# Row-maximum split of the attention units spread over the next unit's score pieces, with the prologue item order, the Vector engine's chain and the last batch adapted

A Trainium2 kernel in raw Bass, reviewed for correctness before it was run.

## The reference

~~~python
import numpy as np
import jax
import jax.numpy as jnp
def _softmax(x, axis=-1):
    return jax.nn.softmax(x, axis=axis)
def _gelu(x):
    return jax.nn.gelu(x, approximate=True)
def _silu(x):
    return jax.nn.silu(x)
def _sigmoid(x):
    return jax.nn.sigmoid(x)
def _layernorm(x, axis=-1, eps=1e-05):
    m = jnp.mean(x, axis=axis, keepdims=True)
    v = jnp.var(x, axis=axis, keepdims=True)
    return (x - m) / jnp.sqrt(v + eps)
def _scatter_add(tgt, idx, src, axis=0):
    return tgt.at[idx].add(src)
def _segment_sum(src, seg, n):
    return jax.ops.segment_sum(src, seg, n)
kernel_name = 'mk_hybrid_d1_jaxref_r8_e5d653'
def setup_inputs(seed: int=0):
    np.random.seed(seed)
    _w = jnp.asarray
    def _L0_attn_a_setup():
        import jax, jax.numpy as jnp
        import numpy as np
        D_MODEL = 128
        N_HEADS = 16
        D_HEAD = D_MODEL // N_HEADS
        M_SLOPE = 0.5
        BATCH = 2
        SEQ = 256
        def _alibi_bias(n_heads, seq_len, m, dtype):
            slopes = m ** jnp.arange(n_heads, dtype=dtype)
            pos = jnp.arange(seq_len, dtype=dtype)
            dist = jnp.abs(pos[:, None] - pos[None, :])
            return -dist[None, :, :] * slopes[:, None, None]
        key = jax.random.key(seed)
        k1, k2, k3 = jax.random.split(key, 3)
        x = jax.random.normal(k1, (BATCH, SEQ, D_MODEL), dtype=jnp.float32)
        qkv_w = jax.random.normal(k2, (3 * D_MODEL, D_MODEL), dtype=jnp.float32) * (1.0 / np.sqrt(D_MODEL))
        qkv_b = jnp.zeros((3 * D_MODEL,), dtype=jnp.float32)
        out_w = jax.random.normal(k3, (D_MODEL, D_MODEL), dtype=jnp.float32) * (1.0 / np.sqrt(D_MODEL))
        out_b = jnp.zeros((D_MODEL,), dtype=jnp.float32)
        return {'x': x, 'qkv_w': qkv_w, 'qkv_b': qkv_b, 'out_w': out_w, 'out_b': out_b}
    _L0_attn_a_in = _L0_attn_a_setup()
    def _L0_attn_b_setup():
        import jax, jax.numpy as jnp
        import numpy as np
        import math
        B, T, C = (2, 256, 128)
        H, L = (16, 64)
        DH = C // H
        DHE = DH // 2
        THETA = 10000.0
        def _rope_cache(t, dim):
            inv_freq = 1.0 / THETA ** (jnp.arange(0, dim, 2, dtype=jnp.float32) / dim)
            freqs = jnp.arange(t, dtype=jnp.float32)[:, None] * inv_freq[None, :]
            emb = jnp.concatenate((freqs, freqs), axis=-1)
            return (jnp.cos(emb), jnp.sin(emb))
        def _apply_rope(x, cos, sin):
            x1 = x[..., 0::2]
            x2 = x[..., 1::2]
            rot = jnp.stack((-x2, x1), axis=-1).reshape(x.shape)
            return x * cos[None, None] + rot * sin[None, None]
        key = jax.random.key(seed)
        ks = jax.random.split(key, 10)
        s = 0.02
        return {'x': jax.random.normal(ks[0], (B, T, C), jnp.float32), 'Wq_down': jax.random.normal(ks[1], (C, H * L), jnp.float32) * s, 'Wk_down': jax.random.normal(ks[2], (C, H * L), jnp.float32) * s, 'Wv_down': jax.random.normal(ks[3], (C, H * L), jnp.float32) * s, 'Wq_up_c': jax.random.normal(ks[4], (L, DHE), jnp.float32) * s, 'Wq_up_e': jax.random.normal(ks[5], (L, DHE), jnp.float32) * s, 'Wk_up_c': jax.random.normal(ks[6], (L, DHE), jnp.float32) * s, 'Wk_up_e': jax.random.normal(ks[7], (L, DHE), jnp.float32) * s, 'Wv_up': jax.random.normal(ks[8], (L, DH), jnp.float32) * s, 'Wc': jax.random.normal(ks[9], (C, C), jnp.float32) * s}
    _L0_attn_b_in = _L0_attn_b_setup()
    def _L0_ffn_setup():
        import jax, jax.numpy as jnp
        import numpy as np
        D_MODEL = 128
        EXPANSION = 4
        D_HIDDEN = D_MODEL * EXPANSION
        NUM_STAGES = int(np.log2(D_HIDDEN))
        def butterfly(y, weights, dim):
            lead = y.shape[:-1]
            for stage in range(weights.shape[0]):
                s = 2 ** stage
                nb = dim // (2 * s)
                yr = y.reshape(*lead, nb, 2, s)
                a = yr[..., 0, :]
                b = yr[..., 1, :]
                w = weights[stage].reshape(nb, s, 2, 2)
                na = w[..., 0, 0] * a + w[..., 0, 1] * b
                nb2 = w[..., 1, 0] * a + w[..., 1, 1] * b
                y = jnp.stack([na, nb2], axis=-2).reshape(*lead, dim)
            return y
        key = jax.random.key(seed)
        ks = jax.random.split(key, 6)
        B, S = (4, 256)
        x = jax.random.normal(ks[0], (B, S, D_MODEL), jnp.float32)
        W_exp = jax.random.normal(ks[1], (D_MODEL, D_HIDDEN), jnp.float32) * 0.02
        b_exp = jnp.zeros((D_HIDDEN,), jnp.float32)
        up_weights = jax.random.normal(ks[2], (NUM_STAGES, D_HIDDEN // 2, 2, 2), jnp.float32) * 0.02
        up_bias = jnp.zeros((D_HIDDEN,), jnp.float32)
        down_weights = jax.random.normal(ks[3], (NUM_STAGES, D_HIDDEN // 2, 2, 2), jnp.float32) * 0.02
        W_con = jax.random.normal(ks[4], (D_HIDDEN, D_MODEL), jnp.float32) * 0.02
        b_con = jnp.zeros((D_MODEL,), jnp.float32)
        down_bias = jnp.zeros((D_MODEL,), jnp.float32)
        return dict(x=x, W_exp=W_exp, b_exp=b_exp, up_weights=up_weights, up_bias=up_bias, down_weights=down_weights, W_con=W_con, b_con=b_con, down_bias=down_bias)
    _L0_ffn_in = _L0_ffn_setup()
    _d = {'L0_attn_a_x': _L0_attn_a_in['x'], 'L0_attn_a_qkv_w': _L0_attn_a_in['qkv_w'], 'L0_attn_a_qkv_b': _L0_attn_a_in['qkv_b'], 'L0_attn_a_out_w': _L0_attn_a_in['out_w'], 'L0_attn_a_out_b': _L0_attn_a_in['out_b'], 'L0_attn_b_Wq_down': _L0_attn_b_in['Wq_down'], 'L0_attn_b_Wk_down': _L0_attn_b_in['Wk_down'], 'L0_attn_b_Wv_down': _L0_attn_b_in['Wv_down'], 'L0_attn_b_Wq_up_c': _L0_attn_b_in['Wq_up_c'], 'L0_attn_b_Wq_up_e': _L0_attn_b_in['Wq_up_e'], 'L0_attn_b_Wk_up_c': _L0_attn_b_in['Wk_up_c'], 'L0_attn_b_Wk_up_e': _L0_attn_b_in['Wk_up_e'], 'L0_attn_b_Wv_up': _L0_attn_b_in['Wv_up'], 'L0_attn_b_Wc': _L0_attn_b_in['Wc'], 'L0_ffn_W_exp': _L0_ffn_in['W_exp'], 'L0_ffn_b_exp': _L0_ffn_in['b_exp'], 'L0_ffn_up_weights': _L0_ffn_in['up_weights'], 'L0_ffn_up_bias': _L0_ffn_in['up_bias'], 'L0_ffn_down_weights': _L0_ffn_in['down_weights'], 'L0_ffn_W_con': _L0_ffn_in['W_con'], 'L0_ffn_b_con': _L0_ffn_in['b_con'], 'L0_ffn_down_bias': _L0_ffn_in['down_bias']}
    _x0 = _d['L0_attn_a_x']
    _d['L0_attn_a_x'] = jax.random.normal(jax.random.fold_in(jax.random.key(seed), 1), (4, 1024, 128), dtype=_x0.dtype)
    del _x0
    return _d
def reference(L0_attn_a_x, L0_attn_a_qkv_w, L0_attn_a_qkv_b, L0_attn_a_out_w, L0_attn_a_out_b, L0_attn_b_Wq_down, L0_attn_b_Wk_down, L0_attn_b_Wv_down, L0_attn_b_Wq_up_c, L0_attn_b_Wq_up_e, L0_attn_b_Wk_up_c, L0_attn_b_Wk_up_e, L0_attn_b_Wv_up, L0_attn_b_Wc, L0_ffn_W_exp, L0_ffn_b_exp, L0_ffn_up_weights, L0_ffn_up_bias, L0_ffn_down_weights, L0_ffn_W_con, L0_ffn_b_con, L0_ffn_down_bias):
    def _L0_attn_a_ref(x, qkv_w, qkv_b, out_w, out_b):
        import jax, jax.numpy as jnp
        import numpy as np
        D_MODEL = 128
        N_HEADS = 16
        D_HEAD = D_MODEL // N_HEADS
        M_SLOPE = 0.5
        BATCH = 2
        SEQ = 256
        def _alibi_bias(n_heads, seq_len, m, dtype):
            slopes = m ** jnp.arange(n_heads, dtype=dtype)
            pos = jnp.arange(seq_len, dtype=dtype)
            dist = jnp.abs(pos[:, None] - pos[None, :])
            return -dist[None, :, :] * slopes[:, None, None]
        batch, seq_len, d_model = x.shape
        qkv = x @ qkv_w.T + qkv_b
        qkv = qkv.reshape(batch, seq_len, N_HEADS, 3 * D_HEAD).transpose(0, 2, 1, 3)
        q, k, v = jnp.split(qkv, 3, axis=-1)
        scale = jnp.sqrt(jnp.asarray(D_HEAD, dtype=x.dtype))
        scores = jnp.einsum('bhid,bhjd->bhij', q, k) / scale
        scores = scores + _alibi_bias(N_HEADS, seq_len, M_SLOPE, x.dtype)[None]
        attn = jax.nn.softmax(scores, axis=-1)
        out = jnp.einsum('bhij,bhjd->bhid', attn, v)
        out = out.transpose(0, 2, 1, 3).reshape(batch, seq_len, d_model)
        return out @ out_w.T + out_b
    def _L0_attn_b_ref(x, Wq_down, Wk_down, Wv_down, Wq_up_c, Wq_up_e, Wk_up_c, Wk_up_e, Wv_up, Wc):
        import jax, jax.numpy as jnp
        import numpy as np
        import math
        B, T, C = (2, 256, 128)
        H, L = (16, 64)
        DH = C // H
        DHE = DH // 2
        THETA = 10000.0
        def _rope_cache(t, dim):
            inv_freq = 1.0 / THETA ** (jnp.arange(0, dim, 2, dtype=jnp.float32) / dim)
            freqs = jnp.arange(t, dtype=jnp.float32)[:, None] * inv_freq[None, :]
            emb = jnp.concatenate((freqs, freqs), axis=-1)
            return (jnp.cos(emb), jnp.sin(emb))
        def _apply_rope(x, cos, sin):
            x1 = x[..., 0::2]
            x2 = x[..., 1::2]
            rot = jnp.stack((-x2, x1), axis=-1).reshape(x.shape)
            return x * cos[None, None] + rot * sin[None, None]
        b, t, c = x.shape
        q_lat = (x @ Wq_down).reshape(b, t, H, L)
        k_lat = (x @ Wk_down).reshape(b, t, H, L)
        v_lat = (x @ Wv_down).reshape(b, t, H, L)
        q_c = jnp.einsum('bthl,ld->bhtd', q_lat, Wq_up_c)
        q_e = jnp.einsum('bthl,ld->bhtd', q_lat, Wq_up_e)
        k_c = jnp.einsum('bthl,ld->bhtd', k_lat, Wk_up_c)
        k_e = jnp.einsum('bthl,ld->bhtd', k_lat, Wk_up_e)
        v = jnp.einsum('bthl,ld->bhtd', v_lat, Wv_up)
        cos, sin = _rope_cache(t, DHE)
        q = jnp.concatenate([q_c, _apply_rope(q_e, cos, sin)], axis=-1)
        k = jnp.concatenate([k_c, _apply_rope(k_e, cos, sin)], axis=-1)
        scale = 1.0 / math.sqrt(DH)
        scores = jnp.einsum('bhqd,bhkd->bhqk', q, k) * scale
        causal = jnp.tril(jnp.ones((t, t), dtype=bool))
        scores = jnp.where(causal[None, None], scores, -jnp.inf)
        att = jax.nn.softmax(scores, axis=-1)
        y = jnp.einsum('bhqk,bhkd->bhqd', att, v)
        y = y.transpose(0, 2, 1, 3).reshape(b, t, c)
        return y @ Wc
    def _L0_ffn_ref(x, W_exp, b_exp, up_weights, up_bias, down_weights, W_con, b_con, down_bias):
        import jax, jax.numpy as jnp
        import numpy as np
        D_MODEL = 128
        EXPANSION = 4
        D_HIDDEN = D_MODEL * EXPANSION
        NUM_STAGES = int(np.log2(D_HIDDEN))
        def butterfly(y, weights, dim):
            lead = y.shape[:-1]
            for stage in range(weights.shape[0]):
                s = 2 ** stage
                nb = dim // (2 * s)
                yr = y.reshape(*lead, nb, 2, s)
                a = yr[..., 0, :]
                b = yr[..., 1, :]
                w = weights[stage].reshape(nb, s, 2, 2)
                na = w[..., 0, 0] * a + w[..., 0, 1] * b
                nb2 = w[..., 1, 0] * a + w[..., 1, 1] * b
                y = jnp.stack([na, nb2], axis=-2).reshape(*lead, dim)
            return y
        h = jnp.einsum('bsd,dh->bsh', x, W_exp) + b_exp
        h = butterfly(h, up_weights, D_HIDDEN)
        h = jax.nn.gelu(h + up_bias, approximate=False)
        h = butterfly(h, down_weights, D_HIDDEN)
        y = jnp.einsum('bsh,hd->bsd', h, W_con) + b_con
        return y + down_bias
    x = L0_attn_a_x
    x = x + _L0_attn_a_ref(_layernorm(x, axis=-1), L0_attn_a_qkv_w, L0_attn_a_qkv_b, L0_attn_a_out_w, L0_attn_a_out_b)
    x = x + _L0_ffn_ref(_layernorm(x, axis=-1), L0_ffn_W_exp, L0_ffn_b_exp, L0_ffn_up_weights, L0_ffn_up_bias, L0_ffn_down_weights, L0_ffn_W_con, L0_ffn_b_con, L0_ffn_down_bias)
    x = x + _L0_attn_b_ref(_layernorm(x, axis=-1), L0_attn_b_Wq_down, L0_attn_b_Wk_down, L0_attn_b_Wv_down, L0_attn_b_Wq_up_c, L0_attn_b_Wq_up_e, L0_attn_b_Wk_up_c, L0_attn_b_Wk_up_e, L0_attn_b_Wv_up, L0_attn_b_Wc)
    x = x + _L0_ffn_ref(_layernorm(x, axis=-1), L0_ffn_W_exp, L0_ffn_b_exp, L0_ffn_up_weights, L0_ffn_up_bias, L0_ffn_down_weights, L0_ffn_W_con, L0_ffn_b_con, L0_ffn_down_bias)
    return x
_drawn_inputs = setup_inputs
def setup_inputs(seed=0):
    import zlib
    import numpy as np
    out = dict(_drawn_inputs(seed))
    spreads = {'L0_attn_a_qkv_b': (0.0, 0.1),
     'L0_attn_a_out_b': (0.0, 0.1),
     'L0_ffn_b_exp': (0.0, 0.1),
     'L0_ffn_up_bias': (0.0, 0.1),
     'L0_ffn_b_con': (0.0, 0.1),
     'L0_ffn_down_bias': (0.0, 0.1)}
    factors = {'L0_attn_b_Wq_down': 8.0,
     'L0_attn_b_Wk_down': 8.0,
     'L0_attn_b_Wv_down': 8.0,
     'L0_attn_b_Wq_up_c': 8.0,
     'L0_attn_b_Wq_up_e': 8.0,
     'L0_attn_b_Wk_up_c': 8.0,
     'L0_attn_b_Wk_up_e': 8.0,
     'L0_attn_b_Wv_up': 8.0,
     'L0_attn_b_Wc': 8.0}
    for name, (base, spread) in spreads.items():
        noise = np.random.default_rng([zlib.crc32(name.encode()), seed]).standard_normal(out[name].shape)
        drawn = base * np.exp(spread * noise) if base else spread * noise
        out[name] = jnp.asarray(drawn.astype(out[name].dtype))
    for name, factor in factors.items():
        out[name] = (out[name] * factor).astype(out[name].dtype)
    return out
~~~

## The kernel before

This version passed the check below.

Parts that the change does not touch are left out, as marked.

~~~python
from contextlib import ExitStack
import numpy as np
import concourse.bass as bass
from concourse import mybir
P = 128
B = 4
T = 1024
D = 128
H = 16
DH = D // H
HG = 4
G = H // HG
KT = T // P
CH = 512
CT = CH // P
NC = T // CH
HID = 512
HC = HID // P
STAGES = 9
LAT = 64
VW = DH + 1
SPLIT = 3
R_SPLIT = SPLIT * SPLIT * DH
R_BIAS = 3 * KT
R_MAX = R_SPLIT + R_BIAS
R_ALL = R_MAX + SPLIT
LEAD = 16
ROWS_LAG = 6
EARLY = 2
SIDES = 3
EPS = 1e-5
SCALE = float(np.float32(1.0) / np.sqrt(np.float32(DH)))
BIG = 1e30
F32 = mybir.dt.float32
BF16 = mybir.dt.bfloat16
ALU = mybir.AluOpType
ACT = mybir.ActivationFunctionType
AX_X = mybir.AxisListType.X
# ... lines 39 to 53 left out
def build(nc, x, out, wqkv, bqk, bv, wout_a, bout, ident, identb, alibi_q, alibi_k, dist, mask,
# ... lines 55 to 57 left out
    with ctx:
        def sb(name, shape, dt=F32):
            return ctx.enter_context(nc.sbuf_tensor(name, shape, dt))
        def sem(name):
            return ctx.enter_context(nc.semaphore(name))
        def sems(name, n):
            return [sem(f"{name}{i}") for i in range(n)]
        def dram(name, shape, dt):
            return nc.dram_tensor(name, shape, dt, kind="Internal").ap()
        X = sb("X", [P, B * KT, D])
        O = sb("O", [P, B * KT, D])
        V = sb("V", [P, B, KT, H * VW])
        QA = sb("QA", [R_ALL, G, HG, T], BF16)
        KA = sb("KA", [R_ALL, G, HG, T], BF16)
        VR = sb("VR", [P, G, KT, HG * VW])
        DIST = sb("DIST", [P, H, P], BF16)
        MASK = sb("MASK", [P, 2, P], BF16)
        IDB = sb("IDB", [P, P], BF16)
        ID = sb("ID", [P, P])
        MX = sb("MX", [P, 2, HG * KT, NC])
        NM = sb("NM", [P, 3, HG * KT])
        MP = sb("MP", [P, 2, SPLIT, HG * KT], BF16)
        MT = sb("MT", [SPLIT * HG * KT, G, P], BF16)
        OT = sb("OT", [P, NC, CH])
        RD = sb("RD", [P, 2, CT * HG])
        WQKV = sb("WQKV", [P, 3, D])
        BQK = sb("BQK", [P, 2])
        BV = sb("BV", [P, D])
        WOUT = sb("WOUT", [P, 2, D])
        BOUT = sb("BOUT", [P, D])
        WB = sb("WB", [P, 5, D])
        UP = sb("UP", [P, 5, DH])
        SIGN = sb("SIGN", [P, DH])
        BD = sb("BD", [P, 5, 2, DH])
        COS = sb("COS", [P, T])
        SIN = sb("SIN", [P, T])
        WUP = sb("WUP", [P, HID])
        BUP = sb("BUP", [P, HC])
        UPB = sb("UPB", [P, HC])
        WDNT = sb("WDNT", [P, HID])
        WDN = sb("WDN", [P, HC, D])
        BEFF = sb("BEFF", [1, HID])
        FB = sb("FB", [P, 2, D])
        HALF = sb("HALF", [P, CT])
        CHAIN = 10 * CH
        WORK = sb("WORK", [P, 2 * CHAIN])
        ROT = WDNT
        SPL = sb("SPL", [P, 2, 2, SPLIT, CH], BF16)
        STATS = sb("STATS", [P, 2, CT, 6])
        MV = sb("MV", [P, 2, CT, 2])
        VE = sb("VE", [P, 2, CT])
        RS = sb("RS", [P, 2, CT])
# ... lines 110 to 118 left out
        PR = WORK[:, 0:4 * 2 * CH].rearrange("p (s h q) -> p s h q", s=4, h=2)
        DOWN = O[:, 0:3 * 8, :].rearrange("p (k j) c -> p k j c", k=3)
        at = 8 * CH
        WST = WORK[:, at:at + 4 * CH].rearrange("p (b w) -> p b w", b=2)
        TMP = WORK[:, at + 4 * CH:at + 6 * CH].rearrange("p (b w) -> p b w", b=4)
        YW = WORK[:, at + 6 * CH:at + 8 * CH].rearrange("p (b w) -> p b w", b=2)
        YB = WORK[:, at + 8 * CH:at + 10 * CH].rearrange("p (b w) -> p b w", b=2)
        YC = WORK[:, at + 10 * CH:at + 12 * CH].rearrange("p (b w) -> p b w", b=2)
        PS = ctx.enter_context(nc.psum_tensor("PS", [P, 8, CH], F32))
        SM_BANK, OT_BANK = 4, 7
# ... lines 129 to 144 left out
        ENGINES = 5
        FIRST_LOADS = 5
# ... lines 147 to 152 left out
        class Chunks:
            def __init__(self, name, layer, attended, ffn, project):
# ... lines 155 to 164 left out
                self.last_xt = [gel[j][:, 0:CH] if ffn else xt[j] for j in range(2)]
                def two(signal, used=True):
                    return sems(f"{name}_{signal}", 2) if used else None
                self.o_copied = two("o_copied", attended)
# ... lines 169 to 190 left out
        CA = Chunks("pa", 0, 0, 0, 0)
        CB = Chunks("pb", 0, 1, 1, 1)
        CC = Chunks("pc", 1, 1, 1, None)
        def slots(e, c, slot, between=None):
            def at(it, k, lag):
                if isinstance(it, int):
# ... lines 197 to 221 left out
        def chunks_pe(pe, c):
# ... lines 223 to 230 left out
            def wide(it, j, n, lhs, rhs):
# ... lines 232 to 234 left out
                else:
                    pe.wait_ge(c.proj_used[j], it * c.projections
                               + (own * c.projections + m - c.first_wide + 1))
                pe.matmul(bank(j, 2 + n % 2), lhs, rhs, start=True, stop=True).then_inc(c.wide_full[j], 1)
            def rows(it, j, src, weights, full):
                for t in range(CT):
                    mm = pe.matmul(bank(j, 1)[:, t * P:(t + 1) * P], src[:, t * P:(t + 1) * P], weights,
# ... lines 242 to 275 left out
            def values(it, j):
# ... lines 277 to 283 left out
                rows(it, j, c.last_xt[j], weights[:, VALUES, :], c.v_full)
            def slot(first, second, third):
                if c.project == 0:
                    do(third, project, 0)
# ... lines 288 to 320 left out
        def chunks_act(act, c):
# ... lines 322 to 348 left out
            def gather(it, j):
# ... lines 350 to 353 left out
                nc.scalar.copy(os_[j].rearrange("p (t d) -> p t d", t=CT),
                               O[:, blocks(it, j), :]).then_inc(c.o_copied[j], 1)
            def slot(first, second, third):
                if first and c.attended:
                    gather(*first)
# ... lines 359 to 393 left out
        def chunks_pool(pool, c):
# ... lines 395 to 401 left out
            def last_part(it, j, qk):
                pool.wait_ge(c.split_step[j], it * c.steps + (c.sums + c.splits * (qk + 1)))
                nc.gpsimd.tensor_tensor(SPL[:, j, qk, 2, :], rest[j][qk], SPL[:, j, qk, 1, :],
                                        ALU.subtract).then_inc(c.parts_done[j], 1)
            def slot(first, second, third):
                if first and c.attended:
                    it, j = first
                    if c.layer == 0:
                        bias(it, j, BOUT[:, :], c.x_biased)
                if first:
                    power(*first, 0)
                if first and c.ffn:
                    it, j = first
                    wait_apart(pool, c.xn_ready[j], it * c.norms + 1)
                    bias(it, j, FB[:, 0, :], c.ffn_biased)
                if second and c.norms == 2:
                    power(*second, 1)
                if third:
                    last_part(*third, 0)
                    last_part(*third, 1)
            slots(pool, c, slot)
        def chunks_dve(dve, c):
            adds = c.attended + c.ffn
            def add(it, j, k, full, used, biased):
# ... lines 426 to 428 left out
                xs = X[:, blocks(it, j), :]
                nc.vector.tensor_tensor(xs, bank(j, 1).rearrange("p (t d) -> p t d", t=CT), xs,
                                        ALU.add).then_inc(c.x_added[j], 1)
                dve.wait_ge(c.x_added[j], it * adds + (k + 1))
                dve.sem_inc(used[j], 1)
            def row_of(it, j, t):
                return X[:, blocks(it, j, 1, t), :].rearrange("p a d -> p (a d)")
            def stats(it, j, k):
                if c.project == 0 and not (isinstance(it, int) and it == 0):
                    dve.wait_ge(x_in, 16 * (B - 1))
                for t in range(CT):
                    s = nc.vector.bn_stats(STATS[:, j, t, :], row_of(it, j, t))
                s.then_inc(c.stats_done[j], 1)
                wait_apart(dve, c.stats_done[j], it * c.norms + (k + 1))
                for t in range(CT):
                    s = nc.vector.bn_aggr(MV[:, j, t, :], STATS[:, j, t, :])
                s.then_inc(c.mv_done[j], 1)
                dve.wait_ge(c.mv_done[j], it * c.norms + (k + 1))
                nc.vector.tensor_scalar(VE[:, j, :], MV[:, j, :, 1], EPS, None, ALU.add).then_inc(c.var_ready[j], 1)
            def norm(it, j, k):
                dve.wait_ge(c.rstd_ready[j], it * c.norms + (k + 1))
                dve.wait_ge(c.turn_free[j], it * c.turns + (c.attended + k + 1 if k else 1))
                for t in range(CT):
                    s = nc.vector.tensor_scalar(xn[j][:, t * P:(t + 1) * P], row_of(it, j, t),
                                                MV[:, j, t, 0:1], RS[:, j, t:t + 1], ALU.subtract, ALU.mult)
                s.then_inc(c.xn_ready[j], 1)
            def project(it, j, qk):
# ... lines 456 to 459 left out
                cols = slice(j * CH, (j + 1) * CH)
                for i, (dst, table) in enumerate(((r, COS), (ROT[:, :], SIN))):
                    n = c.first_wide + 2 * qk + i
                    if qk == 1 and i == 1:
                        dve.wait_ge(c.split_step[j], it * c.steps + 1)
                    dve.wait_ge(c.wide_full[j], it * c.wides + (n + 1))
                    nc.vector.scalar_tensor_tensor(out=dst, in0=bank(j, 2 + n % 2), scalar=scale,
                                                   in1=table[:, cols], op0=ALU.mult,
                                                   op1=ALU.mult).then_inc(c.proj_used[j], 1)
                dve.wait_ge(c.proj_used[j], it * c.projections + (c.projections + 2 * qk + 2))
                nc.vector.tensor_tensor(q, r, ROT[:, :], ALU.add).then_inc(c.split_step[j], 1)
            def split(it, j, qk):
                q, r = q32[j][qk], rest[j][qk]
# ... lines 473 to 475 left out
                else:
                    dve.wait_ge(c.split_step[j], it * c.steps + (qk + 1))
                    nc.vector.tensor_copy(SPL[:, j, qk, 0, :], q).then_inc(c.split_step[j], 1)
                    dve.wait_ge(c.split_step[j], step + 1)
                nc.vector.tensor_tensor(r, q, SPL[:, j, qk, 0, :], ALU.subtract).then_inc(c.split_step[j], 1)
                dve.wait_ge(c.split_step[j], step + c.splits - 1)
                nc.vector.tensor_copy(SPL[:, j, qk, 1, :], r).then_inc(c.split_step[j], 1)
            def values(it, j):
                dve.wait_ge(c.v_full[j], it + 2)
                nc.vector.tensor_tensor(values_of(it, j), bank(j, 1).rearrange("p (t h d) -> p t h d", t=CT, h=H),
                                        BV[:, :].rearrange("p (h d) -> p h d", h=H).unsqueeze(1)
                                        .broadcast_to([P, CT, H, DH]), ALU.add).then_inc(c.v_used[j], 1)
            def slot(first, second, third):
                if first:
                    if c.attended:
# ... lines 491 to 499 left out
                if second:
                    add(*second, 1, c.d_full, c.d_used, c.ffn_biased)
                    if c.norms == 2:
                        stats(*second, 1)
                if third and c.project == 1:
                    project(*third, 1)
                    split(*third, 0)
                if second and c.norms == 2:
                    norm(*second, 1)
                if third:
# ... lines 510 to 512 left out
            for j in range(2):
                for s in (c.y_used, c.d_used, c.v_used):
                    if s is not None:
                        dve.sem_inc(s[j], 1)
                if c.project == 1:
                    dve.sem_inc(c.proj_used[j], c.projections)
            slots(dve, c, slot)
        def chunks_sp(sp, c, following=None):
            def between():
                for j in range(NC):
                    sp.wait_ge(c.stored[j], 32 + 1)
                for g in range(EARLY):
                    load_unit(sp, following, 0, g)
            def slot(first, second, third):
                if c.project is None and second:
                    it, j = second
                    sp.wait_ge(c.x_added[j], it * 2 + 2)
                    sp.dma_start(out[block_of(it), j * CH:(j + 1) * CH, :]
                                 .rearrange("a (t p) d -> p (a t) d", p=P),
                                 X[:, blocks(it, j), :]).then_inc(out_sem, 16)
                if third:
                    it, j = third
                    for qk, scratch in enumerate((qs[c.project], ks[c.project])):
                        sp.wait_ge(c.parts_done[j], it * 2 + (qk + 1))
                        sp.dma_start(scratch[block_of(it), :, :, :, j * CH:(j + 1) * CH]
                                     .rearrange("a s d h t -> (d h) (a s) t"),
                                     SPL[:, j, qk, :, :]).then_inc(c.stored[j], 16)
            if c.project is not None:
                for j in range(2):
                    sp.sem_inc(c.stored[j], 1)
            slots(sp, c, slot, between if following is not None else None)
            if c.project is None:
                sp.wait_ge(out_sem, 16 * NC * B)
        class Attention:
            def __init__(self, layer):
                self.layer = layer
                self.steps, self.pieces = attention_plan(layer == 1)
                self.ns = len(self.steps)
                self.quota = self.shares()
                n = "ab"[layer]
                self.loaded = sems(f"{n}_loaded", G)
                self.maxed = sems(f"{n}_maxed", G)
                self.values = sem(f"{n}_values")
                self.st_full = sem(f"{n}_st_full")
                self.exp_done = sem(f"{n}_exp_done")
                self.pv_done = sem(f"{n}_pv_done")
                self.ot_free = sem(f"{n}_ot_free")
                self.ot_turned = sem(f"{n}_ot_turned")
                self.sm_full = sem(f"{n}_sm_full")
                self.sm_free = sem(f"{n}_sm_free")
                self.parts = sem(f"{n}_parts")
                self.dchain = sem(f"{n}_dchain")
                self.before = [("piece", 0, i) for i in range(len(self.pieces))] + [("rows", 0)]
                self.before += [("piece", 1, i) for i in range(LEAD)]
                self.base = len(self.before)
                self.steady = [(g, s, x) for g in range(G) for s in range(self.ns) for x in self.items(g, s)]
                self.total = len(self.steady)
                self.final = [y for y in self.steady if y[2][0] == "out" or y[2][1] < G]
                steady = [k % SIDES for k in range(self.total)]
                before = steady[-self.base:]
                self.slots_before = self.distances([], before)
                self.slots_steady = self.distances(steady, steady)
                self.slots_final = self.distances(steady, steady[:len(self.final)])
            def distances(self, history, slots):
                whole = history + slots
                result = []
                for k in range(len(history), len(whole)):
                    d = next((d for d in range(1, k + 1) if whole[k - d] == whole[k]), None)
                    result.append((whole[k], d))
                return result
            def shares(self):
                n = len(self.pieces)
                cost = [self.pieces[(i + LEAD) % n][3] + 64 for i in range(n)]
                weight = [(CH - lo) * 2 + (256 if 0 <= kb * P - qc * CH < CH else 0) + 64
                          for qc, kb, lo in self.steps]
                quota, i, spent, done = [], 0, 0, 0
                for w in weight:
                    done += w
                    first = i
                    while i < n and spent + cost[i] / 2 < sum(cost) * done / sum(weight):
                        spent += cost[i]
                        i += 1
                    quota.append(i - first)
                quota[-1] += n - i
                return quota
            def items(self, g, s):
                n = len(self.pieces)
                first = g * n + sum(self.quota[:s]) + LEAD
                items = []
                for p in range(first, first + self.quota[s]):
                    items.append(("piece", p // n + 1, p % n))
                    if p % n == ROWS_LAG - 1:
                        items.append(("rows", p // n))
                half = next(i for i, (qc, _, _) in enumerate(self.steps) if qc == 1)
                if s == half + 3:
                    items.append(("out", g, 0))
                if g and s == 2:
                    items.append(("out", g - 1, 1))
                if g == G - 1 and s == self.ns - 1:
                    items.append(("out", g, 1))
                return items
            def side(self, it, last, g, s):
                items, slots = (self.final, self.slots_final) if last else (self.steady, self.slots_steady)
                return [(it * self.total + (self.base + k), slots[k][0], slots[k][1], x)
                        for k, (gg, ss, x) in enumerate(items) if (gg, ss) == (g, s)]
        AA, AB = Attention(0), Attention(1)
        def batches(e, body):
            with e.Fori(0, B - 1) as it:
                body(it, False)
            body(B - 1, True)
        def unit_of(it, g):
            return (it, g) if g < G else (it + 1, g - G)
        def attention_pe(pe, a):
            ns = a.ns
            def scores(it, g, s, pair, m):
                b, g = unit_of(it, g)
                qc, kb, lo = a.steps[s]
                if s == 0 and pair == 0:
                    pe.wait_ge(a.maxed[g], (b + 1) * 48)
                if m is not None:
                    pe.wait_ge(a.exp_done, m)
                for hh in range(2):
# ... lines 635 to 637 left out
                    mm = pe.matmul(PS[:, 2 * pair + hh, lo:CH], KA[:, g, h, kb * P:(kb + 1) * P],
                                   QA[:, g, h, qc * CH + lo:(qc + 1) * CH], start=True, stop=not has)
                    if has:
                        block = DIST[:, g * HG + h, :] if a.layer == 0 else MASK[:, 0, :]
                        mm = pe.matmul(PS[:, 2 * pair + hh, diagonal:diagonal + P], IDB[:, :], block,
                                       start=False, stop=True)
                mm.then_inc(a.st_full, 1)
            def weighted(it, g, s):
# ... lines 646 to 651 left out
                pe.wait_ge(a.exp_done, t * 2 + 2)
                last = s + 1 == ns or a.steps[s + 1][0] != qc
                for h in range(HG):
                    mm = pe.matmul(PS[32 * h:32 * h + VW, OT_BANK, lo:CH],
                                   VR[:, g, kb, h * VW:(h + 1) * VW],
                                   PR[:, 2 * ((g * ns + s) % 2) + h // 2, h % 2, lo:CH],
                                   start=(kb == 0), stop=last)
                mm.then_inc(a.pv_done, 1)
            def side(n, slot, back, item, it=0):
                kind = item[0]
                if back is not None:
                    pe.wait_ge(a.sm_free, n - (back - 1))
                bank_ = PS[:, SM_BANK + slot, :]
                if kind == "piece":
                    b, g = unit_of(it, item[1])
                    h, qt, half, width, diagonal = a.pieces[item[2]]
                    if item[2] == 0:
                        pe.wait_ge(a.loaded[g], (b + 1) * 16 * (SPLIT + 1))
                    mm = pe.matmul(bank_[:, 0:width], QA[0:R_MAX, g, h, qt * P:(qt + 1) * P],
                                   KA[0:R_MAX, g, h, half * CH:half * CH + width],
                                   start=True, stop=diagonal is None)
                    if diagonal is not None:
                        block = DIST[:, g * HG + h, :] if a.layer == 0 else MASK[:, 1, :]
                        mm = pe.matmul(bank_[:, diagonal:diagonal + P], IDB[:, :], block, start=False, stop=True)
                elif kind == "rows":
                    pe.wait_ge(a.parts, it * G + (item[1] + 1))
                    mm = pe.transpose(bank_.bitcast(BF16)[0:SPLIT * HG * KT, 0:P],
                                      MP[:, item[1] % 2, :, :].rearrange("p s r -> p (s r)"), IDB[:, :])
                else:
                    o = NC * item[1] + item[2]
                    pe.wait_ge(a.ot_free, it * (G * NC) + (o + 2))
                    for t in range(CT):
                        mm = pe.transpose(bank_[:, t * P:(t + 1) * P], OT[:, item[2], t * P:(t + 1) * P], ID[:, :])
                mm.then_inc(a.sm_full, 1)
            pe.sem_inc(a.pv_done, 1)
            for n, item in enumerate(a.before):
                side(n, *a.slots_before[n], item)
            if a.layer == 0:
                pe.wait_ge(fold_copied, 1)
            for pair in range(2):
                scores(0, 0, 0, pair, None)
            def body(it, last):
                for g in range(G):
                    for s in range(ns):
                        todo = a.side(it, last, g, s)
                        following = (g, s + 1) if s + 1 < ns else (g + 1, 0)
                        t = it * (G * ns) + (g * ns + s)
                        cuts = [len(todo) * i // 4 for i in range(4)]
                        for pair in range(2):
                            if not (last and following[0] == G):
                                scores(it, following[0], following[1], pair, t * 2 + (pair + 1))
                            for x in todo[cuts[pair]:cuts[pair + 1]]:
                                side(*x, it)
                        weighted(it, g, s)
                        for x in todo[cuts[2]:]:
                            side(*x, it)
            batches(pe, body)
        def attention_act(act, a):
            ns = a.ns
            def exps(it, g, s, pair, first=False):
                lo = a.steps[s][2]
                t = it * (G * ns) + (g * ns + s)
                act.wait_ge(a.st_full, t * 2 + (pair + 1))
                if not first:
                    act.wait_ge(a.pv_done, t)
                nc.scalar.activation(PR[:, 2 * ((g * ns + s) % 2) + pair, :, lo:CH],
                                     PS[:, 2 * pair:2 * pair + 2, lo:CH], ACT.Exp).then_inc(a.exp_done, 1)
            act.sem_inc(a.ot_free, 1)
            for pair in range(2):
                exps(0, 0, 0, pair, True)
            def body(it, last):
                for g in range(G):
                    for s in range(ns):
                        qc = a.steps[s][0]
                        for pair in range(2):
                            f = (g, s + 1) if s + 1 < ns else (g + 1, 0)
                            if not (last and f[0] == G):
                                exps(it, f[0], f[1], pair)
                        if s + 1 == ns or a.steps[s + 1][0] != qc:
                            t = it * (G * ns) + (g * ns + s)
                            act.wait_ge(a.pv_done, t + 2)
                            act.wait_ge(a.ot_turned, it * (G * NC) + (NC * g + qc + 1))
                            nc.scalar.copy(OT[:, qc, :], PS[:, OT_BANK, :]).then_inc(a.ot_free, 1)
            batches(act, body)
        def attention_dve(dve, a):
            RCHAIN = 5
            def split_max(it, g):
                v = it * G + g
                b2 = g % 2
                mx, mp = MX[:, b2, :, :], MP[:, b2, :, :]
                ops = [lambda: nc.vector.tensor_reduce(NM[:, 0, :], mx, AX_X, ALU.max, negate=True),
                       lambda: nc.vector.tensor_copy(mp[:, 0, :], NM[:, 0, :]),
                       lambda: nc.vector.tensor_tensor(NM[:, 1, :], NM[:, 0, :], mp[:, 0, :], ALU.subtract),
                       lambda: nc.vector.tensor_copy(mp[:, 1, :], NM[:, 1, :])]
                for k, op in enumerate(ops):
                    dve.wait_ge(a.dchain, v * RCHAIN + (k + 1))
                    op().then_inc(a.dchain, 1)
                dve.wait_ge(a.dchain, v * RCHAIN + 5)
                nc.vector.tensor_tensor(mp[:, 2, :], NM[:, 1, :], mp[:, 1, :], ALU.subtract).then_inc(a.parts, 1)
            def side(it, n, slot, item):
                kind = item[0]
                dve.wait_ge(a.sm_full, n + 1)
                bank_ = PS[:, SM_BANK + slot, :]
                if kind == "piece":
                    h, qt, half, width, _ = a.pieces[item[2]]
                    last = item[2] == len(a.pieces) - 1
                    nc.vector.tensor_reduce(MX[:, item[1] % 2, h * KT + qt, half:half + 1], bank_[:, 0:width],
                                            AX_X, ALU.max).then_inc(a.sm_free, 1)
                    if last:
                        dve.wait_ge(a.sm_free, n + 1)
                        dve.sem_inc(a.dchain, 1)
                        split_max(it, item[1])
                elif kind == "rows":
                    nc.vector.tensor_copy(MT[:, item[1] % G, :],
                                          bank_.bitcast(BF16)[0:SPLIT * HG * KT, 0:P]).then_inc(a.sm_free, 1)
                else:
                    g, qc = item[1], item[2]
                    o = NC * g + qc
                    rows = bank_.rearrange("p (t h r) -> p t h r", t=CT, h=HG)
                    rd = RD[:, qc, :].rearrange("p (t h) -> p t h", t=CT)
                    nc.vector.reciprocal(rd, rows[:, :, :, DH]).then_inc(a.ot_turned, 1)
                    dve.wait_ge(a.ot_turned, it * (G * NC) + (o + 3))
                    dst = O[:, bass.ds(it * KT + qc * CT, CT), g * HG * DH:(g + 1) * HG * DH]
                    nc.vector.tensor_tensor(dst.rearrange("p t (h d) -> p t h d", h=HG), rows[:, :, :, 0:DH],
                                            rd.unsqueeze(3).broadcast_to([P, CT, HG, DH]),
                                            ALU.mult).then_inc(a.sm_free, 1)
            dve.sem_inc(a.ot_turned, 2)
            for n, item in enumerate(a.before):
                side(0, n, a.slots_before[n][0], item)
            def body(it, last):
                for g in range(G):
                    for s in range(ns):
                        for n, slot, _, item in a.side(it, last, g, s):
                            side(it, n, slot, item)
            ns = a.ns
            batches(dve, body)
        def attention_pool(pool, a, extra):
            def values(b, g):
                nc.gpsimd.tensor_copy(VR[:, g, :, :].unsqueeze(1),
                                      V[:, bass.ds(b, 1), :, g * HG * VW:(g + 1) * HG * VW]).then_inc(a.values, 1)
            for g in range(G):
                values(0, g)
            extra(pool)
            with pool.Fori(0, B - 1) as it:
                for g in range(G):
                    wait_apart(pool, a.pv_done, it * (G * a.ns) + ((g + 1) * a.ns + 1))
                    values(it + 1, g)
        def load_unit(sp, a, b, g):
            heads = slice(g * HG, (g + 1) * HG)
            for i in range(SPLIT):
                sp.dma_start(QA[SPLIT * i * DH:SPLIT * (i + 1) * DH, g, :, :].rearrange("r h t -> r (h t)"),
                             qs[a.layer][bass.ds(b, 1), i, :, heads, :].rearrange("a d h t -> a d (h t)")
                             .broadcast_to([SPLIT, DH, HG * T])).then_inc(a.loaded[g], 16)
            sp.dma_start(KA[0:R_SPLIT, g, :, :].rearrange("r h t -> r (h t)"),
                         ks[a.layer][bass.ds(b, 1), :, :, heads, :].rearrange("a s d h t -> a (s d) (h t)")
                         .broadcast_to([SPLIT, SPLIT * DH, HG * T])).then_inc(a.loaded[g], 16)
        def attention_sp(sp, a, before, n):
            def maxima(g, item):
                sp.wait_ge(a.sm_free, item + 1)
                for i in range(SPLIT):
                    sp.dma_start(QA[R_MAX + i:R_MAX + i + 1, g, :, :].rearrange("a h (q t) -> a (h q) t", t=P),
                                 MT[i * HG * KT:(i + 1) * HG * KT, g, :]).then_inc(a.maxed[g], 16)
            sp.drain().then_inc(phase, 1)
            for j in range(NC):
                sp.wait_ge(before.stored[j], 32 * B + 1)
            for g in range(EARLY, G):
                load_unit(sp, a, 0, g)
            sp.wait_ge(phase, ENGINES * n)
            maxima(0, len(a.pieces))
            def body(it, last):
                for g in range(G):
                    for s in range(a.ns):
                        for number, _, _, item in a.side(it, last, g, s):
                            if item[0] == "rows":
                                maxima(item[1] % G, number)
                    if not last:
                        sp.wait_ge(a.exp_done, it * (2 * G * a.ns) + 2 * (g + 1) * a.ns)
                        load_unit(sp, a, it + 1, g)
            batches(sp, body)
        def butterflies(pool):
# ... lines 832 to 837 left out
            def stage(stage, tensors, w, crossed):
                s = 2 ** stage
                wv = w.rearrange("p (n s k) -> p n s k", s=s, k=4)
                for src, dst, rows in tensors:
                    v = src.rearrange("p (n k s) -> p n k s", k=2, s=s)
                    o = dst.rearrange("p (n k s) -> p n k s", k=2, s=s)
                    t = [TMP[0:rows, i, :].rearrange("p (n s) -> p n s", s=s) for i in range(4)]
                    for i, (k, l) in enumerate(((0, 0), (1, 1), (2, 0), (3, 1))):
                        if crossed:
                            k = {0: 0, 1: 2, 2: 1, 3: 3}[k]
                        op(t[i], wv[0:rows, :, :, k], v[0:rows, :, l, :], ALU.mult)
                    settle()
                    op(o[0:rows, :, 0, :], t[0], t[1], ALU.add)
                    op(o[0:rows, :, 1, :], t[2], t[3], ALU.add)
                    settle()
            def load(n):
# ... lines 854 to 857 left out
            for n in range(2 * STAGES):
                pool.wait_ge(bfly_in[n % 2], 16 * (n // 2 + 1))
                i = n % STAGES
                last = i == STAGES - 1
                if n < STAGES:
                    stage(i, [(YW[:, i % 2, :], WUP[:, :] if last else YW[:, (i + 1) % 2, :], P),
                              (YB[:, i % 2, :], BEFF[:, :] if last else YB[:, (i + 1) % 2, :], 1)],
                          WST[:, n % 2, :], False)
                else:
                    stage(STAGES - 1 - i, [(YC[:, i % 2, :], WDNT[:, :] if last else YC[:, (i + 1) % 2, :], P)],
                          WST[:, n % 2, :], True)
                if n + 2 < 2 * STAGES:
                    load(n + 2)
# ... lines 871 to 902 left out
        def _(pool):
            nc.gpsimd.memset(HALF[:, :], -0.5).then_inc(fold, 1)
            nc.gpsimd.memset(V[:, :, :, :].rearrange("p b k (h w) -> p (b k h) w", w=VW)[:, :, DH:VW], 1.0)
            nc.gpsimd.memset(MX[:, :, :, :], -3.0e38)
            nc.gpsimd.memset(BD[:, :, :, :], 0.0).then_inc(fold, 1)
            pool.wait_ge(fold, 2)
# ... lines 909 to 919 left out
            end_phase(pool, 3)
            nc.gpsimd.memset(MX[:, :, :, :], -3.0e38)
            chunks_pool(pool, CB)
            end_phase(pool, 4)
            attention_pool(pool, AB, lambda pool: None)
            end_phase(pool, 5)
            chunks_pool(pool, CC)
        @block.scalar
        def _(act):
# ... lines 929 to 945 left out
            chunks_act(act, CC)
        @block.vector
        def _(dve):
            dve.wait_ge(first_in, 16 * FIRST_LOADS)
# ... lines 950 to 952 left out
            for kind in (1, 3):
                s = nc.vector.tensor_tensor(UP[:, kind, :], UP[:, kind, :], SIGN[:, :], ALU.mult)
            s.then_inc(fold, 1)
            dve.wait_ge(fold, 3)
# ... lines 957 to 1027 left out
def kernel(**inputs):
# ... lines 1029 to 1064 left out
    args = {k[3:]: nc.dram_tensor(k, v.shape, mybir.dt.from_np(v.dtype), kind="ExternalInput").ap()
            for k, v in arrays.items()}
    out = nc.dram_tensor("out", (B, T, D), F32, kind="ExternalOutput").ap()
# ... lines 1068 to 1071 left out
~~~

## The change

After the last score piece of a unit, the Vector engine used to run five dependent small operations back to back, splitting the row maxima into three bf16 parts and waiting on its own semaphore between them. The change runs one of these steps after each of pieces 0 to 4 of the following unit, so the latency of each step hides behind a large reduction. The prologue now places the transpose of unit 0's parts after `ROWS_LAG` pieces of unit 1, which is the spacing the steady loop already has. In the last batch no unit follows unit 3, so its five steps run directly after its last piece.

~~~diff
--- before.py
+++ after.py
@@ -561,10 +561,11 @@
                 self.sm_full = sem(f"{n}_sm_full")
                 self.sm_free = sem(f"{n}_sm_free")
                 self.parts = sem(f"{n}_parts")
                 self.dchain = sem(f"{n}_dchain")
-                self.before = [("piece", 0, i) for i in range(len(self.pieces))] + [("rows", 0)]
-                self.before += [("piece", 1, i) for i in range(LEAD)]
+                self.before = [("piece", 0, i) for i in range(len(self.pieces))]
+                self.before += [("piece", 1, i) for i in range(ROWS_LAG)] + [("rows", 0)]
+                self.before += [("piece", 1, i) for i in range(ROWS_LAG, LEAD)]
                 self.base = len(self.before)
                 self.steady = [(g, s, x) for g in range(G) for s in range(self.ns) for x in self.items(g, s)]
                 self.total = len(self.steady)
                 self.final = [y for y in self.steady if y[2][0] == "out" or y[2][1] < G]
@@ -733,35 +734,38 @@
                             act.wait_ge(a.ot_turned, it * (G * NC) + (NC * g + qc + 1))
                             nc.scalar.copy(OT[:, qc, :], PS[:, OT_BANK, :]).then_inc(a.ot_free, 1)
             batches(act, body)
         def attention_dve(dve, a):
-            RCHAIN = 5
-            def split_max(it, g):
+            def split_max(it, g, k, n):
                 v = it * G + g
-                b2 = g % 2
-                mx, mp = MX[:, b2, :, :], MP[:, b2, :, :]
-                ops = [lambda: nc.vector.tensor_reduce(NM[:, 0, :], mx, AX_X, ALU.max, negate=True),
-                       lambda: nc.vector.tensor_copy(mp[:, 0, :], NM[:, 0, :]),
-                       lambda: nc.vector.tensor_tensor(NM[:, 1, :], NM[:, 0, :], mp[:, 0, :], ALU.subtract),
-                       lambda: nc.vector.tensor_copy(mp[:, 1, :], NM[:, 1, :])]
-                for k, op in enumerate(ops):
-                    dve.wait_ge(a.dchain, v * RCHAIN + (k + 1))
-                    op().then_inc(a.dchain, 1)
-                dve.wait_ge(a.dchain, v * RCHAIN + 5)
-                nc.vector.tensor_tensor(mp[:, 2, :], NM[:, 1, :], mp[:, 1, :], ALU.subtract).then_inc(a.parts, 1)
-            def side(it, n, slot, item):
+                mx, mp = MX[:, g % 2, :, :], MP[:, g % 2, :, :]
+                if k == 0:
+                    dve.wait_ge(a.sm_free, n)
+                    dve.sem_inc(a.dchain, 1)
+                dve.wait_ge(a.dchain, v * 5 + (k + 1))
+                if k == 0:
+                    nc.vector.tensor_reduce(NM[:, 0, :], mx, AX_X, ALU.max, negate=True).then_inc(a.dchain, 1)
+                elif k == 1:
+                    nc.vector.tensor_copy(mp[:, 0, :], NM[:, 0, :]).then_inc(a.dchain, 1)
+                elif k == 2:
+                    nc.vector.tensor_tensor(NM[:, 1, :], NM[:, 0, :], mp[:, 0, :], ALU.subtract).then_inc(a.dchain, 1)
+                elif k == 3:
+                    nc.vector.tensor_copy(mp[:, 1, :], NM[:, 1, :]).then_inc(a.dchain, 1)
+                else:
+                    nc.vector.tensor_tensor(mp[:, 2, :], NM[:, 1, :], mp[:, 1, :], ALU.subtract).then_inc(a.parts, 1)
+            def side(it, n, slot, item, last=False):
                 kind = item[0]
                 dve.wait_ge(a.sm_full, n + 1)
                 bank_ = PS[:, SM_BANK + slot, :]
                 if kind == "piece":
                     h, qt, half, width, _ = a.pieces[item[2]]
-                    last = item[2] == len(a.pieces) - 1
                     nc.vector.tensor_reduce(MX[:, item[1] % 2, h * KT + qt, half:half + 1], bank_[:, 0:width],
                                             AX_X, ALU.max).then_inc(a.sm_free, 1)
-                    if last:
-                        dve.wait_ge(a.sm_free, n + 1)
-                        dve.sem_inc(a.dchain, 1)
-                        split_max(it, item[1])
+                    if item[1] and item[2] < 5:
+                        split_max(it, item[1] - 1, item[2], n)
+                    if last and item[1] == G - 1 and item[2] == len(a.pieces) - 1:
+                        for k in range(5):
+                            split_max(it, item[1], k, n + 1)
                 elif kind == "rows":
                     nc.vector.tensor_copy(MT[:, item[1] % G, :],
                                           bank_.bitcast(BF16)[0:SPLIT * HG * KT, 0:P]).then_inc(a.sm_free, 1)
                 else:
@@ -781,9 +785,9 @@
             def body(it, last):
                 for g in range(G):
                     for s in range(ns):
                         for n, slot, _, item in a.side(it, last, g, s):
-                            side(it, n, slot, item)
+                            side(it, n, slot, item, last)
             ns = a.ns
             batches(dve, body)
         def attention_pool(pool, a, extra):
             def values(b, g):
~~~

## The check

The check is the build for the chip, then a run in the instruction-level simulator with its race detector on. The run must end, and the outputs must be finite and agree with the reference within bounds. The ways it can end:

A. it passes
B. a data race: two accesses to the same memory (SBUF, PSUM or DRAM) that nothing orders, a PSUM bank conflict among them
C. a semaphore race: a wait that different increments can meet, or an increment or clear that is not ordered with a wait and can change what the wait sees
D. deadlock or hang: instructions wait on each other for ever, whether the build finds the cycle, the simulator stops, or the run times out
E. NaN or inf turns up in an output or on the way
F. wrong values: finite, but they differ from the reference by more than the check allows
G. a read of memory that was never written or still holds another tile's data, or an access out of bounds
H. the build refuses the kernel: no space, an operand or instruction that the hardware rules do not allow, or a check of the builder such as low-precision accumulation
I. the chip stops the program with an error

## The review, before the run

Write N for `len(a.pieces)`. The shape of `MX` suggests 64 in the layer without a mask, and fewer under the causal mask.

**Handover of unit 0's maxima (`MT`, `sm_free`, SP queue): least trusted.** DVE writes `MT[:, 0, :]` in the rows item, and SP copies it into `QA[R_MAX + i ...]`. The only order between them is `sp.wait_ge(a.sm_free, item + 1)` in `maxima`.
- In the steady loop `item` is `number`, taken from `a.side`, so it follows the list. For the prologue it is a constant: `maxima(0, len(a.pieces))`.
- The old list put `("rows", 0)` at index N, so the wait for N + 1 covered its copy. The new list has N pieces of unit 0, then `ROWS_LAG` = 6 pieces of unit 1, then rows 0 at index N + 6. Its copy is increment N + 7.
- The diff does not touch `attention_sp`, so SP still waits for N + 1. That value now means only that piece (1, 0) was reduced. With N = 64, SP passes at 65 and needs 71.
- At that moment DVE still has five reductions, up to five split steps, the wait for PE's transpose and the `MT` copy ahead of it. Three DMAs read `MT[i * 32:(i + 1) * 32, 0, :]` meanwhile.
- Nothing else orders the pair. `phase` is reached before the pieces start. DVE's copy waits only for `sm_full`, and the DMAs' `maxed` increments are awaited by PE later, in `scores`.
- In layer 0 the DMA would also read `MT` bytes that no shown code has written (NaN in the simulator). In layer 1 it would read layer 0's maxima. The unordered DMA read against the DVE write is present whatever the timing.

**Split chain (`dchain`).** Each unit v gives one `sem_inc` plus four operation increments, five in all, against waits of v*5 + 1 to v*5 + 5. `v = it * G + g` with `g = item[1] - 1` gives 0 in the prologue and it*4 + 1 to it*4 + 4 in the body, with no gap or repeat. The `sem_inc` of v + 1 follows step 4 of v, which waited for all five. Safe.

**`MX`.** Step 0 waits `sm_free >= n`, where n is the index of the next unit's piece 0, so every piece of the unit being split has finished. That next unit writes the other half. The half being read is written again only one unit later, after step 1 has waited for step 0. Safe.

**`NM` and `MP`.** Rows v stands after piece (v + 1, 5), hence after step 4. DVE then waits for PE's transpose, so the steps of v + 1 cannot overwrite live parts. `MP` alternates by parity and G is even. Safe.

**`parts`.** One increment per unit; rows g waits it*G + g + 1. Step 4 sits after piece 4, and PE issues piece 5 before rows. With three side banks, piece 5 needs only piece 2 freed, so there is no cycle. Safe.

**Last batch.** `final` drops pieces of units 4 and 5 but keeps rows 3. Unit 3's five steps run after its last piece, with `n + 1` covering that piece. Units 1 and 2 are split under pieces of units 2 and 3. `last` is a Python bool, False in the loop. Safe.

**Prologue slots.** The list length is unchanged, so `base`, `slots_before` and the bank rotation stay consistent. Unit 1's `loaded` wait moves before rows 0, but its loads are issued early and do not depend on the maxima. No deadlock.

**Numerics and legality.** The five operations, shapes and dtypes are the same as before.

The race detector should report the unordered pair on `MT`. A NaN or unwritten-read check on the DMA could fire earlier.

A 3%, B 73%, C 3%, D 2%, E 8%, F 3%, G 7%, H 1%, I 0%.

Forecast: B.

## The result

The version read memory that it had not written, or went out of bounds.

~~~text
RuntimeError: Attempt to read data for sbuf tensor MT (id: 19) accessed memory that's uninitialized
~~~

## The repair

A later version passed the same check. Against the failing version:

~~~diff
--- before.py
+++ after.py
@@ -815,19 +815,19 @@
                 for i in range(SPLIT):
                     sp.dma_start(QA[R_MAX + i:R_MAX + i + 1, g, :, :].rearrange("a h (q t) -> a (h q) t", t=P),
                                  MT[i * HG * KT:(i + 1) * HG * KT, g, :]).then_inc(a.maxed[g], 16)
             sp.drain().then_inc(phase, 1)
             for j in range(NC):
                 sp.wait_ge(before.stored[j], 32 * B + 1)
             for g in range(EARLY, G):
                 load_unit(sp, a, 0, g)
             sp.wait_ge(phase, ENGINES * n)
-            maxima(0, len(a.pieces))
+            maxima(0, a.before.index(("rows", 0)))
             def body(it, last):
                 for g in range(G):
                     for s in range(a.ns):
                         for number, _, _, item in a.side(it, last, g, s):
                             if item[0] == "rows":
                                 maxima(item[1] % G, number)
                     if not last:
                         sp.wait_ge(a.exp_done, it * (2 * G * a.ns) + 2 * (g + 1) * a.ns)
                         load_unit(sp, a, it + 1, g)
~~~

## Why

The fault is one constant in `attention_sp` that the change left behind: `maxima(0, len(a.pieces))`. Inside `maxima` it becomes `sp.wait_ge(a.sm_free, item + 1)`. That wait is all that orders SP's three DMAs out of `MT[i * HG * KT:(i + 1) * HG * KT, g, :]` after the Vector engine's copy into `MT[:, item[1] % G, :]`.

Every side item gives `sm_free` one increment, in list order, so item number i is finished when the count reaches i + 1. Write N for `len(a.pieces)`.

- Before the change, `self.before` held N pieces of unit 0 and then `("rows", 0)`. The rows item had number N, and the wait for N + 1 was met by the copy into `MT` itself.
- After the change, `self.before` holds N pieces of unit 0, then `ROWS_LAG` = 6 pieces of unit 1, then `("rows", 0)`. The rows item has number N + 6 and its copy gives increment N + 7. The wait still asks for N + 1, which is now met by the reduction of piece 0 of unit 1.

When SP passes, the Vector engine still has to run the five split steps of unit 0, five more reductions of unit 1 and the copy. The copy also waits for a PE transpose, and that transpose waits for `a.parts`. So the DMA is well ahead of the write.

In layer 0 this copy is the first write to `MT` in the code shown. The DMA therefore reads bytes that nothing has written, and the tool stops with "Attempt to read data for sbuf tensor MT (id: 19) accessed memory that's uninitialized". The message names no instruction. In the code shown, `maxima` is the only reader of `MT`, and its steady-state calls pass `number`, taken from the list itself, so they stayed right.

The repair changes that single line to `maxima(0, a.before.index(("rows", 0)))`. The index is N + 6, so the wait is for N + 7, the increment attached to the copy. This cures the fault: the DMA now starts only after the data it needs has been written, and the unordered read and write of `MT` go away too. On the old list the same expression gives N. The other lines in the repair's diff are context and are unchanged. The version with this line passed, so the reworked split chain, the new list order and the last-batch path in the first change needed no correction to pass this check.

In layer 1 the same early read would have found layer 0's parts in `MT[:, 0, :]`. Those bytes are written, so the test for unwritten reads would stay silent there, and the missing order and the stale data would remain (not run). Whether the race detector would have reported the pair if the run had gone on is not settled.

## On a chip

Yes, it can do harm: the code leaves the DMA unordered with the write, so it can copy whatever bytes `MT` holds into the `QA` rows for batch 0, unit 0, left over from earlier use of SBUF in layer 0 and from layer 0's maxima in layer 1. The Trainium skill's page "Trainium Architecture — The Big Picture" calls unsynchronised access to the same memory a real hazard. How wrong the output would be depends on those bytes, because softmax cancels a finite offset per query unless the exponential overflows or underflows; nothing shown measures it.

## The review in hindsight

The review named the cause exactly, the stale `maxima(0, len(a.pieces))` with N + 1 awaited and N + 7 needed, but chose B (73%) and gave G only 7%.

The step that went wrong is the choice of what fires first: "The race detector should report the unordered pair on `MT`." The pair is indeed unordered, but the review ranked the race report ahead of anything else. Its own count pointed the other way. SP passes six increments before the copy, so the read comes first in time, and in layer 0 that copy is the first write to `MT` in the code shown. At the moment of the read there is no earlier write to conflict with, only unwritten bytes.

The review had said this too: "In layer 0 the DMA would also read `MT` bytes that no shown code has written (NaN in the simulator)", and that an unwritten-read check "could fire earlier". It then left that outcome at 7%, below E at 8%.

The checks it recorded as safe, on `dchain`, `MX`, `NM`, `MP`, `parts` and the last batch, agree with the repaired version passing.

## What to carry to other kernels

When a change moves an item in a numbered work list, find every wait on that list's counter, including those on other engines, and recompute each constant that stood for the item's position. Taking the number from the list, as the steady loop and the repair do, lets the wait follow the item when the order changes, as long as each item gives the counter one increment in list order. When a wait is too short, work out which access comes first in time: a read that runs ahead of the buffer's first ever write can be stopped as a read of unwritten memory.
